# A change to a kernel

A Trainium2 kernel in raw Bass. Each change is traced through the code before it is run; then its result is given, and at the end why.

## The inputs

From the reference program:

~~~python
kernel_name = 'mk_metaformer_d1_conv_nchw256_r2_1e14a9'
~~~

The reference program's inputs, by name, type and shape:

~~~text
x: float32 [32, 128, 56, 56]
L0_conv_w: float32 [128, 128, 3, 3]
L0_conv_b: float32 [128]
L0_conv_gamma: float32 [128]
L0_conv_beta: float32 [128]
L0_ffn_attention_mask: float32 [8, 1, 1, 2048]
L0_ffn_wr: float32 [128, 1]
L0_ffn_br: float32 [1]
L0_ffn_w1: float32 [128, 512]
L0_ffn_b1: float32 [512]
L0_ffn_w2: float32 [512, 128]
L0_ffn_b2: float32 [128]
~~~

## The kernel

This version passes the check below.

~~~python
import numpy as np
import concourse.bass as bass
from concourse import mybir
from contextlib import ExitStack
C = 128
SIDE = 56
TOK = SIDE * SIDE
ROWS = 8
T = ROWS * SIDE
NCH = TOK // T
TAPS = 9
PAD = SIDE + 2
TILE = 112
NT = TOK // TILE
TPG = T // TILE
HID = 512
NB = HID // C
TOP = max(1, int(0.5 * TOK)) - 1
HALF = (NCH + 1) // 2
CAND = 16
SUB = C // CAND
SLEN = TOK // SUB
ROUNDS = 8
MR_ROWS, MR_COLS = 98, 32
EPS = 1e-5
PIECES = 3
T_SCALE = 1024.0
W_TOP = 2.0 ** 14
K_ID, K_CEN, K_STRI, K_TRIU, K_ONES, K_CAND, K_CIDX, K_MHALF, K_END = (
    0, 128, 256, 384, 416, 544, 560, 561, 561 + NT)
def constants():
    t = np.zeros((C, K_END), np.float32)
    p, q = np.arange(C)[:, None], np.arange(C)[None, :]
    t[:, K_ID:K_ID + C] = p == q
    t[:, K_CEN:K_CEN + C] = (p == q) - 1.0 / C
    t[:, K_CAND:K_CAND + CAND - 1] = p % CAND == q[:, 1:CAND]
    t[:, K_STRI:K_STRI + C] = p < q
    t[:, K_TRIU:K_TRIU + MR_COLS] = p <= q[:, :MR_COLS]
    t[:, K_ONES:K_ONES + C] = 1.0
    t[:, K_CIDX] = np.arange(C) % CAND
    t[:, K_MHALF:K_END] = -0.5
    return t
POS = 2 * NB * NCH
RELU_AT = [9, 14, 18, 22, 37, 39, 45]
TRANSPOSE_AT = [1, 3, 4, 5, 9, 10, 11]
VAR_AT = 14
STAT_AT = 23
NORM_AT = [31, 39, 47, 54, 63, 71, 76]
BASE_AT = [34, 42, 52, 58, 65, 73, 79]
ROUTER_AT = [15, 16, 17, 20, 21, 23, 27]
COUNT_AT = [35, 39, 42, 46, 50, 53, 58, 61]
MASK_AT = 66
SCAN_AT = 69
OUT_AT = [19, 24, 29, 33, 38, 45, 52]
def block_kernel(nc, consts, x_in, cw_in, cb_in, gamma_in, beta_in, wr_in, br_in, w1_in, b1_in,
                 w2_in, b2_in, out, n_img):
    f32, f32r = mybir.dt.float32, mybir.dt.float32r
    bf16, f16, i32 = mybir.dt.bfloat16, mybir.dt.float16, mybir.dt.int32
    ALU = mybir.AluOpType
    ACT = mybir.ActivationFunctionType
    AX = mybir.AxisListType
    x_v = x_in.rearrange("b c h w -> (b c) (h w)")
    out_v = out.rearrange("b c h w -> (b c) (h w)")
    y_dram = nc.dram_tensor("y_int", [n_img * C, TOK], f16).ap()
    w_dram = nc.dram_tensor("w_row", [n_img, TOK], f32).ap()
    with ExitStack() as ctx:
        def sb(name, shape, dt):
            return ctx.enter_context(nc.sbuf_tensor(name, shape, dt))
        def sem(name):
            return ctx.enter_context(nc.semaphore(name))
        kt = sb("kt", [C, K_END], f32)
        ident = kt[:, K_ID:K_ID + C]
        centre_r = sb("centre_r", [C, C], f32r)
        ones_b = sb("ones_b", [C, C], bf16)
        cwT = sb("cwT", [C, TAPS, C], bf16)
        w1_h = sb("w1_h", [C, HID], f16)
        w1_l = sb("w1_l", [C, HID], f16)
        w1_s = sb("w1_s", [C, HID], f32)
        w2_c = sb("w2_c", [C, NB, C], f32)
        b1c = sb("b1c", [C, NB], f32)
        cols = sb("cols", [C, 8], f32)
        cb_c, gamma_c, beta_c, b2_c, wr_c, br_c = (cols[:, i:i + 1] for i in range(6))
        wsel_h = sb("wsel_h", [C, 2 * C], f16)
        wsel_l = sb("wsel_l", [C, 2 * C], f16)
        wr_s = sb("wr_s", [C, 1], f32)
        norms = sb("norms", [C, 2], f32)
        roots = sb("roots", [C, 2], f32)
        up = sb("up", [C, 2], f32)
        undo = sb("undo", [C, 2], f32)
        sm = sb("sm", [C, 32], f32)
        (bound, abs_sum, bn_ve, bn_r, mean_y, bias_d) = (sm[:, i:i + 1] for i in range(6))
        half = sm[:, 6:8]
        squares = sm[:, 8:10]
        wmean = sm[:, 16:16 + TAPS]
        bn_mv = sm[:, 26:28]
        ident_b = sb("ident_b", [C, C], bf16)
        steps = sb("steps", [C, ROUNDS], f32)
        candc = sb("candc", [C, ROUNDS], f32)
        neg_b = sb("neg_b", [C, 1], f32)
        cand0 = sb("cand0", [C, 1], f32)
        alpha = sb("alpha", [C, 1], f32)
        bn_s = sb("bn_s", [C, 1], f32)
        bn_t = sb("bn_t", [C, 1], f32)
        xb = [sb(f"xb{b}", [C, TOK], f32) for b in range(2)]
        y16 = [sb(f"y16{b}", [C, TOK], f16) for b in range(2)]
        base = [sb(f"base{b}", [C, TOK], f32) for b in range(2)]
        yo = [sb(f"yo{b}", [C, TOK], f32) for b in range(2)]
        th = sb("th", [C, TOK], f16)
        tl = sb("tl", [C, TOK], f16)
        sg = [yo[b][:, 0:PAD * PAD // 2].bitcast(bf16).rearrange("p (r w) -> p r w", w=PAD) for b in range(2)]
        bnst = base[0][:, 0:n_img * NCH * 6].rearrange("p (g s) -> p g s", s=6)
        xh = [sb(f"xh{b}", [C, T], f32r) for b in range(2)]
        xl = [sb(f"xl{b}", [C, T], f32r) for b in range(2)]
        zr = [sb(f"zr{b}", [C, T], f32) for b in range(2)]
        ur = [sb(f"ur{b}", [C, T], f32) for b in range(2)]
        tr = [sb(f"tr{b}", [C, T], f32) for b in range(2)]
        hs = [sb(f"hs{b}", [C, NB, T], f32) for b in range(2)]
        cw, cwc = (o[:, TOK - C * TAPS:TOK] for o in yo)
        cwa = base[1][:, 0:C * TAPS]
        cws = base[1][:, C * TAPS:C * TAPS * 3 // 2].bitcast(bf16).rearrange("o (t i) -> o t i", i=C)
        w1_f = base[1][:, 2 * C * TAPS:2 * C * TAPS + HID]
        rows = sb("rows", [C, TOK], bf16)
        st = sb("st", [TILE, NT, 6], f32)
        stw = sb("stw", [TILE, 6, NT], f32)
        rm = sb("rm", [TILE, 2, NT], f32)
        rms = sb("rms", [NT, PIECES, 2, TILE], bf16)
        rrest = sb("rrest", [NT, 2, TILE], f32)
        wrow = sb("wrow", [NCH, T], f32)
        wse = sb("wse", [C, SLEN], f32)
        junk = sb("junk", [C, SLEN], bf16)
        wk = sb("wk", [MR_ROWS, MR_COLS], f32)
        mk = sb("mk", [MR_ROWS, 8, MR_COLS], f32)
        mks = sb("mks", [MR_ROWS, PIECES, MR_COLS], bf16)
        grest = sb("grest", [MR_ROWS, MR_COLS], f32)
        et = sb("et", [MR_COLS, MR_ROWS], f32)
        srch = sb("srch", [C, 8], f32)
        lo_c, cand_c, rowg_c, rowe_c, off_c, idx_c = (srch[:, i:i + 1] for i in range(6))
        cnt_c = sb("cnt_c", [C, 1], f16)
        cand_sel = sb("cand_sel", [C, CAND - 1], f16)
        reached = sb("reached", [C, CAND - 1], f32)
        ps = ctx.enter_context(nc.psum_tensor("ps", [C, 8, 512], f32))
        H_BANK, Y_BANK, T_BANK, BC0, BC1 = 0, 4, 5, 6, 7
        CEN_BANK, CONV_BANK = 0, 2
        ties_sb = mk[:, 2, :]
        cnt_ps = ps[:, T_BANK, 0:CAND - 1]
        off_ps = ps[0:MR_ROWS, T_BANK, T:T + 1]
        cw_loaded = sem("cw_loaded")
        kt_loaded = sem("kt_loaded")
        x0_begun = sem("x0_begun")
        params_in = sem("params_in")
        prep = sem("prep")
        prep_pool = sem("prep_pool")
        squares_ready = sem("squares_ready")
        squares_summed = sem("squares_summed")
        bound_ready = sem("bound_ready")
        bound_rooted = sem("bound_rooted")
        cw_centred = sem("cw_centred")
        abs_summed = sem("abs_summed")
        cw_signed = sem("cw_signed")
        cw_transposed = sem("cw_transposed")
        tables_ready = sem("tables_ready")
        var_bn_ready = sem("var_bn_ready")
        bn_rooted = sem("bn_rooted")
        cw_ready = sem("cw_ready")
        border_clear = sem("border_clear")
        x_in_s = [sem(f"x_in{b}") for b in range(2)]
        xh_ready = sem("xh_ready")
        split_ready = sem("split_ready")
        centred = sem("centred")
        signed = sem("signed")
        conv_done = sem("conv_done")
        y_copied = sem("y_copied")
        bn_taken = sem("bn_taken")
        y_saved = [sem(f"y_saved{b}") for b in range(2)]
        coef_ready = sem("coef_ready")
        xy_in = [[sem(f"xy_in{b}_{part}") for part in range(2)] for b in range(2)]
        relu_ready = sem("relu_ready")
        x1_ready = sem("x1_ready")
        transposed = sem("transposed")
        stats_taken = sem("stats_taken")
        stat_step = sem("stat_step")
        var_ready = sem("var_ready")
        rstd_ready = sem("rstd_ready")
        mr_ready = sem("mr_ready")
        stat_rows = sem("stat_rows")
        rms_h = sem("rms_h")
        rms_ready = sem("rms_ready")
        norm_rows_in = sem("norm_rows_in")
        bc_stats = sem("bc_stats")
        u_ready = sem("u_ready")
        t_ready = sem("t_ready")
        base_ready = sem("base_ready")
        th_ready = sem("th_ready")
        tl_ready = sem("tl_ready")
        w_done = sem("w_done")
        w_taken = sem("w_taken")
        w_saved = sem("w_saved")
        w_search_in = sem("w_search_in")
        w_mask_in = sem("w_mask_in")
        part_counts = sem("part_counts")
        counts_summed = sem("counts_summed")
        search_step = sem("search_step")
        mask_step = sem("mask_step")
        ties_ready = sem("ties_ready")
        ties_t = sem("ties_t")
        ties_copied = sem("ties_copied")
        ties_scanned = sem("ties_scanned")
        gate_ready = sem("gate_ready")
        gate_rows_in = sem("gate_rows_in")
        bc_gate = sem("bc_gate")
        h_done = sem("h_done")
        h_ready = sem("h_ready")
        y_done = sem("y_done")
        y_taken = sem("y_taken")
        gated = sem("gated")
        out_ready = sem("out_ready")
        out_saved = [sem(f"out_saved{b}") for b in range(2)]
        def wait_count(eng, semaphore, value):
            if not (isinstance(value, int) and value <= 0):
                eng.wait_ge(semaphore, value)
        def pairs(eng, body, first, last, lo, hi):
            for n in range(lo, first):
                body(n, n % 2)
            turns = (last - first) // 2
            with eng.Fori(0, turns) as k:
                body(k * 2 + first, first % 2)
                body(k * 2 + (first + 1), (first + 1) % 2)
            for n in range(first + 2 * turns, hi):
                body(n, n % 2)
        def is_int(n):
            return isinstance(n, int)
        def has(n, low=0, high=n_img):
            return not is_int(n) or low <= n < high
        def cut(t, c, size=T):
            return t[:, c * size:(c + 1) * size]
        LOW_PART_AT = [p + 1 for p in NORM_AT]
        def due(table, shift, n, b, pos):
            steps = [table] if is_int(table) else table
            found = []
            for at, m, mb in ((pos, n + shift, (b + shift) % 2), (pos + POS, n + shift - 1, (b + shift + 1) % 2)):
                if at in steps and has(m):
                    found.append((m, mb, steps.index(at)))
            return found
        def done(table, shift, n, pos):
            steps = [table] if is_int(table) else table
            if is_int(n):
                return sum((m - shift) * POS + p < n * POS + pos for m in range(n_img) for p in steps)
            return (n + shift) * len(steps) + (sum(p < pos for p in steps) - sum(p - POS >= pos for p in steps))
        MASK_STEPS = 9
        PART = (slice(0, HALF * T), slice(HALF * T, TOK))
        P1 = (1, n_img - 1)
        P2 = (3, n_img - 3)
        block = ctx.enter_context(nc.Block())
        @block.sync
        def _(sp):
            sp.dma_start(cw, cw_in.rearrange("o i h w -> o (i h w)")).then_inc(cw_loaded, 16)
            sp.dma_start(xb[0][:, 0:HALF * T], x_v[0:C, 0:HALF * T]).then_inc(x0_begun, 16)
            sp.dma_start(xb[0][:, HALF * T:TOK], x_v[0:C, HALF * T:TOK]).then_inc(x_in_s[0], 16)
            sp.dma_start(xb[1][:, :], x_v[C:2 * C, :]).then_inc(x_in_s[1], 16)
            sp.dma_start(w1_f, w1_in).then_inc(params_in, 16)
            sp.dma_start(w2_c[:, :, :], w2_in.rearrange("(n p) d -> p n d", p=C)).then_inc(params_in, 16)
            for i, p in enumerate((cb_in, gamma_in, beta_in, b2_in)):
                sp.dma_start(cols[:, i:i + 1], p.rearrange("(c a) -> c a", a=1)).then_inc(params_in, 16)
            sp.dma_start(wr_c, wr_in).then_inc(params_in, 16)
            sp.dma_start(br_c, br_in.rearrange("(a n) -> a n", a=1).to_broadcast([C, 1])).then_inc(params_in, 16)
            for j in range(NB):
                sp.dma_start(b1c[:, j:j + 1], b1_in[j * C:(j + 1) * C].rearrange("(c a) -> c a", a=1)
                             ).then_inc(params_in, 16)
            def load_x(n, b, part):
                sp.dma_start(xb[b][:, PART[part]], x_v[bass.ds(n * C, C), PART[part]]).then_inc(xy_in[b][part], 16)
            def load_y(n, b, part):
                sp.dma_start(y16[b][:, PART[part]], y_dram[bass.ds(n * C, C), PART[part]]
                             ).then_inc(xy_in[b][part], 16)
            def phase1(n, b):
                sp.wait_ge(split_ready, (n + 1) * NCH)
                if has(n + 2):
                    sp.dma_start(xb[b][:, :], x_v[bass.ds((n + 2) * C, C), :]).then_inc(x_in_s[b], 16)
                else:
                    for part in range(2):
                        load_x(n + 2 - n_img, b, part)
                sp.wait_ge(y_copied, (n + 1) * NCH)
                sp.dma_start(y_dram[bass.ds(n * C, C), :], y16[b][:, :]).then_inc(y_saved[b], 16)
            pairs(sp, phase1, 1, n_img - 2, 0, n_img)
            for b in range(2):
                sp.wait_ge(y_saved[b], 16 * (n_img // 2))
                sp.wait_ge(bn_taken, (n_img - 1 + b) * NCH)
                for part in range(2):
                    load_y(b, b, part)
            def store(n, b, part):
                sp.wait_ge(out_ready, n * NCH + (HALF, NCH)[part])
                sp.dma_start(out_v[bass.ds(n * C, C), PART[part]], yo[b][:, PART[part]]).then_inc(out_saved[b], 16)
            def phase2(n, b):
                if has(n + 2, 2):
                    sp.wait_ge(base_ready, n * NCH + HALF)
                    load_x(n + 2, b, 0)
                    load_y(n + 2, b, 0)
                if has(n - 1):
                    sp.wait_ge(gate_ready, n)
                    for s in range(PIECES):
                        sp.dma_start(rows[64 + s:65 + s, :].rearrange("a (r t) -> a r t", t=MR_COLS),
                                     mks[:, s, :]).then_inc(gate_rows_in, 16)
                if has(n + 1):
                    sp.wait_ge(rms_ready, n + 2)
                    for q in range(2):
                        for s in range(PIECES):
                            sp.dma_start(rows[32 * q + s:32 * q + s + 1, :].rearrange("a (j p) -> a j p", p=TILE),
                                         rms[:, s, q, :]).then_inc(norm_rows_in, 16)
                if has(n):
                    sp.wait_ge(w_taken, n + 1)
                    sp.dma_start(w_dram[bass.ds(n, 1), :].rearrange("a (c t) -> (a c) t", t=T),
                                 wrow[:, :]).then_inc(w_saved, 16)
                    sp.wait_ge(w_saved, (n + 1) * 16)
                    w_n = w_dram[bass.ds(n, 1), :]
                    sp.dma_start(wse[:, :], w_n.rearrange("a (s t) -> s a t", s=SUB).to_broadcast([SUB, CAND, SLEN])
                                 ).then_inc(w_search_in, 16)
                    sp.dma_start(wk[:, :], w_n.rearrange("a (r t) -> (a r) t", t=MR_COLS)).then_inc(w_mask_in, 16)
                if has(n + 2, 2):
                    sp.wait_ge(base_ready, (n + 1) * NCH)
                    load_x(n + 2, b, 1)
                    load_y(n + 2, b, 1)
                if has(n - 1):
                    store(n - 1, 1 - b, 0)
                    store(n - 1, 1 - b, 1)
            pairs(sp, phase2, *P2, -2, n_img + 1)
            for b in range(2):
                sp.wait_ge(out_saved[b], 32 * (n_img // 2))
        @block.gpsimd
        def _(pool):
            for b in range(2):
                nc.gpsimd.memset(sg[b], 0.0).then_inc(border_clear, 1)
            nc.gpsimd.memset(wsel_h[:, :], 0.0).then_inc(prep_pool, 1)
            nc.gpsimd.memset(wsel_l[:, :], 0.0).then_inc(prep_pool, 1)
            pool.wait_ge(bound_ready, 1)
            nc.gpsimd.tensor_tensor(roots[:, :], norms[:, :], half, ALU.pow).then_inc(bound_rooted, 1)
            pool.wait_ge(var_bn_ready, 1)
            nc.gpsimd.tensor_tensor(bn_r, bn_ve, kt[:, K_MHALF:K_MHALF + 1], ALU.pow).then_inc(bn_rooted, 1)
            def residual(n, b, c):
                pool.wait_ge(relu_ready, n * NCH + c + 1)
                nc.gpsimd.tensor_tensor(cut(xb[b], c), cut(xb[b], c), zr[(b + c) % 2][:, :],
                                        ALU.add).then_inc(x1_ready, 1)
            def low_part(n, b, c):
                pool.wait_ge(th_ready, n * NCH + c + 1)
                nc.gpsimd.tensor_tensor(cut(tl, c), tr[(b + c) % 2][:, :], cut(th, c),
                                        ALU.subtract).then_inc(tl_ready, 1)
            def add_base(m, b, c):
                g = m * NCH + c
                pool.wait_ge(gated, g + 1)
                pool.wait_ge(base_ready, g + 1)
                nc.gpsimd.tensor_tensor(cut(yo[b], c), cut(yo[b], c), cut(base[b], c),
                                        ALU.add).then_inc(out_ready, 1)
            def phase2(n, b):
                for pos in range(POS):
                    for m, mb, _ in due(VAR_AT + 1, 1, n, b, pos):
                        pool.wait_ge(var_ready, m + 1)
                        nc.gpsimd.tensor_tensor(rm[:, 0, :], stw[:, 5, :], kt[0:TILE, K_MHALF:K_END],
                                                ALU.pow).then_inc(rstd_ready, 1)
                    for m, mb, c in due(RELU_AT, 2, n, b, pos):
                        residual(m, mb, c)
                    for m, mb, c in due(LOW_PART_AT, 1, n, b, pos):
                        if has(m - 1):
                            pool.wait_ge(h_done, ((m - 1) * NCH + c + 1) * NB)
                            pool.wait_ge(w_done, m)
                        low_part(m, mb, c)
                    for m, mb, c in due([p + 1 for p in OUT_AT], -1, n, b, pos):
                        add_base(m, mb, c)
            pairs(pool, phase2, *P2, -2, n_img + 1)
        @block.scalar
        def _(act):
            act.dma_start(kt[:, :], consts).then_inc(kt_loaded, 16)
            act.wait_ge(cw_centred, 1)
            nc.scalar.activation(cwa, cwc, ACT.Abs, accum_out=abs_sum).then_inc(abs_summed, 1)
            nc.scalar.activation(cws, cwc.rearrange("o (i t) -> o t i", t=TAPS),
                                 ACT.Sign).then_inc(cw_signed, 1)
            for t in range(TAPS):
                act.wait_ge(cw_transposed, t + 1)
                nc.scalar.activation(cwT[:, t, :], ps[:, t % 2, 0:C // 2].bitcast(bf16),
                                     ACT.Copy).then_inc(cw_ready, 1)
            def sign(n, b, c):
                g = n * NCH + c
                act.wait_ge(centred, g + 1)
                if c == 0:
                    if has(n - 2):
                        act.wait_ge(conv_done, (n - 1) * NCH)
                    if is_int(n) and n < 2:
                        act.wait_ge(border_clear, n + 1)
                bank = CEN_BANK + (b + c) % 2
                nc.scalar.activation(sg[b][:, 1 + c * ROWS:1 + (c + 1) * ROWS, 1:1 + SIDE],
                                     ps[:, bank, 0:T].rearrange("p (r w) -> p r w", w=SIDE),
                                     ACT.Sign).then_inc(signed, 1)
            for c in range(NCH):
                sign(0, 0, c)
            def phase1(n, b):
                for c in range(NCH):
                    act.wait_ge(conv_done, n * NCH + c + 1)
                    if c == 0 and has(n - 2):
                        act.wait_ge(y_saved[b], (n - b) * 8)
                        act.wait_ge(bn_taken, (n - 1) * NCH)
                    nc.scalar.activation(cut(y16[b], c), ps[:, CONV_BANK + (b + c) % 2, 0:T],
                                         ACT.Copy).then_inc(y_copied, 1)
                    if has(n + 1):
                        sign(n + 1, 1 - b, c)
            pairs(act, phase1, 3, n_img - 1, 0, n_img)
            act.wait_ge(coef_ready, 2)
            def phase2(n, b):
                for pos in range(POS):
                    slot, j = divmod(pos, 2 * NB)
                    if j < NB and has(n):
                        g = n * NCH + slot
                        act.wait_ge(h_done, g * NB + j + 1)
                        if j == 0:
                            wait_count(act, y_done, g - 1)
                        nc.scalar.activation(hs[(b + slot) % 2][:, j, :], ps[:, H_BANK + j, 0:T],
                                             ACT.Gelu_apprx_tanh, bias=b1c[:, j:j + 1],
                                             scale=undo[:, 1:2]).then_inc(h_ready, 1)
                    if j == 2 * NB - 1 and (has(n) and slot > 0 or slot == 0 and has(n - 1)):
                        c = (slot - 1) % NCH
                        m, mb = (n, b) if slot > 0 else (n - 1, 1 - b)
                        act.wait_ge(y_done, m * NCH + c + 1)
                        if c == 0 and has(m - 2):
                            act.wait_ge(out_saved[mb], (m - mb) * 16)
                        nc.scalar.activation(cut(yo[mb], c), ps[:, Y_BANK, 0:T], ACT.Identity,
                                             bias=b2_c).then_inc(y_taken, 1)
                    for m, mb, c in due(RELU_AT, 2, n, b, pos):
                        if c in (0, HALF):
                            act.wait_ge(xy_in[mb][c // HALF], (m - mb) * 16 + 32)
                        wait_count(act, x1_ready, m * NCH + c - 1)
                        nc.scalar.activation(zr[(mb + c) % 2][:, :], cut(y16[mb], c), ACT.Relu,
                                             bias=bn_t[:, :], scale=bn_s[:, :]).then_inc(relu_ready, 1)
                    for m, mb, c in due(LOW_PART_AT, 1, n, b, pos):
                        if has(m - 1):
                            act.wait_ge(h_done, ((m - 1) * NCH + c + 1) * NB)
                            act.wait_ge(w_done, m)
                        act.wait_ge(t_ready, m * NCH + c + 1)
                        nc.scalar.activation(cut(th, c), tr[(mb + c) % 2][:, :], ACT.Copy).then_inc(th_ready, 1)
            pairs(act, phase2, *P2, -2, n_img + 1)
        @block.vector
        def _(dve):
            done = [0]
            def link(ins):
                done[0] += 1
                ins.then_inc(prep, 1)
                dve.wait_ge(prep, done[0])
            V = nc.vector
            dve.wait_ge(kt_loaded, 16)
            V.tensor_copy(ident_b[:, :], ident).then_inc(tables_ready, 1)
            V.tensor_copy(centre_r[:, :], kt[:, K_CEN:K_CEN + C]).then_inc(tables_ready, 1)
            def split(n, b, c):
                g = n * NCH + c
                if is_int(n) and n == 0:
                    if c in (0, HALF):
                        dve.wait_ge(x_in_s[0] if c else x0_begun, 16)
                elif c == 0:
                    dve.wait_ge(x_in_s[b], (n - b) * 8 + 16)
                wait_count(dve, centred, g - 1)
                V.tensor_copy(xh[(b + c) % 2][:, :], cut(xb[b], c)).then_inc(xh_ready, 1)
            def split_low(n, b, c):
                dve.wait_ge(xh_ready, n * NCH + c + 1)
                V.tensor_tensor(xl[(b + c) % 2][:, :], cut(xb[b], c), xh[(b + c) % 2][:, :].bitcast(f32),
                                ALU.subtract).then_inc(split_ready, 1)
            dve.wait_ge(cw_loaded, 16)
            link(V.tensor_reduce(wmean, cw.rearrange("o (i t) -> o t i", t=TAPS), AX.X, ALU.add))
            link(V.tensor_scalar(wmean, wmean, 1.0 / C, None, ALU.mult))
            cw3 = cw.rearrange("o (i t) -> o i t", t=TAPS)
            cwc3 = cwc.rearrange("o (i t) -> o i t", t=TAPS)
            for t in range(TAPS):
                last = V.tensor_scalar(cwc3[:, :, t], cw3[:, :, t], wmean[:, t:t + 1], -1.0, ALU.subtract, ALU.max)
            link(last)
            V.tensor_scalar(cwc, cwc, 1.0, None, ALU.min).then_inc(cw_centred, 1)
            for c in range(NCH):
                split(0, 0, c)
                split_low(0, 0, c)
            def batch_stats(n, b, c):
                g = n * NCH + c
                dve.wait_ge(y_copied, g + 1)
                V.bn_stats(bnst[:, bass.ds(g, 1), :], cut(y16[b], c)).then_inc(bn_taken, 1)
            def phase1(n, b):
                for c in range(NCH):
                    if has(n + 1):
                        split(n + 1, 1 - b, c)
                        split_low(n + 1, 1 - b, c)
                    if c:
                        batch_stats(n, b, c - 1)
                    elif has(n - 1):
                        batch_stats(n - 1, 1 - b, NCH - 1)
            phase1(0, 0)
            dve.wait_ge(params_in, 16 * N_PARAMS)
            V.tensor_copy(cand_sel[:, :], kt[:, K_CAND:K_CAND + CAND - 1])
            V.tensor_copy(ones_b[:, :], kt[:, K_ONES:K_ONES + C])
            V.memset(half, 0.5)
            V.tensor_tensor(squares[:, 0:1], wr_c, wr_c, ALU.mult)
            link(V.tensor_tensor(w1_s[:, :], w1_f, w1_f, ALU.mult))
            V.tensor_reduce(squares[:, 1:2], w1_s[:, :], AX.X, ALU.add).then_inc(squares_ready, 1)
            phase1(1, 1)
            dve.wait_ge(squares_summed, 1)
            link(V.tensor_scalar(norms[:, :], ps[:, BC0, 0:2], float(C), 1e-30, ALU.mult, ALU.add))
            V.tensor_scalar(norms[:, 1:2], norms[:, 1:2], 1.0 / C, None, ALU.mult).then_inc(bound_ready, 1)
            phase1(2, 0)
            dve.wait_ge(bound_rooted, 1)
            link(V.tensor_scalar(undo[:, :].bitcast(i32), roots[:, :].bitcast(i32), 0x7F800000, None,
                                 ALU.bitwise_and))
            link(V.tensor_scalar(undo[:, :], undo[:, :], 1.0 / W_TOP, None, ALU.mult))
            link(V.reciprocal(up[:, :], undo[:, :]))
            V.tensor_scalar(undo[:, :], undo[:, :], 1.0 / T_SCALE, None, ALU.mult)
            V.tensor_scalar(w1_s[:, :], w1_f, up[:, 1:2], None, ALU.mult)
            link(V.tensor_scalar(wr_s[:, :], wr_c, up[:, 0:1], None, ALU.mult))
            dve.wait_ge(prep_pool, 2)
            V.tensor_copy(w1_h[:, :], w1_s[:, :])
            link(V.tensor_copy(wsel_h[:, C:C + 1], wr_s[:, :]))
            V.tensor_tensor(w1_l[:, :], w1_s[:, :], w1_h[:, :], ALU.subtract)
            link(V.tensor_tensor(wsel_l[:, C:C + 1], wr_s[:, :], wsel_h[:, C:C + 1], ALU.subtract))
            link(V.scalar_tensor_tensor(lo_c, br_c, -1.0, br_c, ALU.mult, ALU.max))
            link(V.tensor_tensor(bound, roots[:, 0:1], lo_c, ALU.add))
            link(V.tensor_scalar(bound.bitcast(i32), bound.bitcast(i32), 0x7F800000, None, ALU.bitwise_and))
            link(V.tensor_scalar(neg_b[:, :], bound, -2.0, None, ALU.mult))
            for r in range(ROUNDS):
                last = V.tensor_scalar(steps[:, r:r + 1], neg_b[:, :], -2.0 / CAND ** (r + 1), None, ALU.mult)
            link(last)
            link(V.tensor_scalar(candc[:, :], steps[:, :], kt[:, K_CIDX:K_CIDX + 1], None, ALU.mult))
            link(V.tensor_tensor(cand0[:, :], neg_b[:, :], candc[:, 0:1], ALU.add))
            pairs(dve, phase1, 3, n_img - 1, 3, n_img)
            batch_stats(n_img - 1, (n_img - 1) % 2, NCH - 1)
            dve.wait_ge(bn_taken, n_img * NCH)
            link(V.bn_aggr(bn_mv, bnst[:, :, :]))
            dve.wait_ge(abs_summed, 1)
            link(V.tensor_scalar(alpha[:, :], abs_sum, 1.0 / (C * TAPS), None, ALU.mult))
            link(V.scalar_tensor_tensor(mean_y, bn_mv[:, 0:1], alpha[:, :], cb_c, ALU.mult, ALU.add))
            link(V.tensor_scalar(bn_ve, bn_mv[:, 1:2], alpha[:, :], alpha[:, :], ALU.mult, ALU.mult))
            V.tensor_scalar(bn_ve, bn_ve, EPS, None, ALU.add).then_inc(var_bn_ready, 1)
            link(V.tensor_tensor(bias_d, cb_c, mean_y, ALU.subtract))
            dve.wait_ge(bn_rooted, 1)
            link(V.tensor_tensor(bn_r, bn_r, gamma_c, ALU.mult))
            V.tensor_tensor(bn_s[:, :], bn_r, alpha[:, :], ALU.mult).then_inc(coef_ready, 1)
            V.scalar_tensor_tensor(bn_t[:, :], bias_d, bn_r, beta_c, ALU.mult, ALU.add).then_inc(coef_ready, 1)
            def tile_stats(m, c):
                dve.wait_ge(transposed, m * NCH + c + 1)
                for i in range(TPG):
                    last = V.bn_stats(st[:, c * TPG + i, :], ps[0:TILE, BC0 + c % 2, i * C:(i + 1) * C])
                last.then_inc(stats_taken, 1)
            STAT_STEPS = 6
            mean2, dif, m2sum, sq, var_c, ve_c = (stw[:, i, :] for i in range(6))
            def link_stat(ins, m, j):
                ins.then_inc(stat_step, 1)
                dve.wait_ge(stat_step, m * STAT_STEPS + j)
            def token_variance(m):
                dve.wait_ge(stats_taken, (m + 1) * NCH)
                V.tensor_tensor(mean2, st[:, :, 1], st[:, :, 4], ALU.add)
                link_stat(V.tensor_tensor(dif, st[:, :, 1], st[:, :, 4], ALU.subtract), m, 1)
                V.tensor_tensor(m2sum, st[:, :, 2], st[:, :, 5], ALU.add)
                link_stat(V.tensor_tensor(sq, dif, dif, ALU.mult), m, 2)
                link_stat(V.scalar_tensor_tensor(var_c, sq, C / 4.0, m2sum, ALU.mult, ALU.add), m, 3)
                V.tensor_scalar(ve_c, var_c, 1.0 / C / T_SCALE ** 2, EPS / T_SCALE ** 2, ALU.mult,
                                ALU.add).then_inc(var_ready, 1)
            def mean_over_std(m):
                dve.wait_ge(rstd_ready, m + 1)
                V.scalar_tensor_tensor(rm[:, 1, :], mean2, 0.5, rm[:, 0, :], ALU.mult, ALU.mult).then_inc(mr_ready, 1)
            def split_stats(m):
                dve.wait_ge(stat_rows, m + 1)
                src = ps[0:NT, BC0, 0:2 * C].rearrange("j (q p) -> j q p", q=2)[:, :, 0:TILE]
                link_stat(V.tensor_copy(rms[:, 0, :, :], src), m, 4)
                link_stat(V.tensor_tensor(rrest[:, :, :], src, rms[:, 0, :, :], ALU.subtract), m, 5)
                link_stat(V.tensor_copy(rms[:, 1, :, :], rrest[:, :, :]), m, 6)
                V.tensor_tensor(rms[:, 2, :, :], rrest[:, :, :], rms[:, 1, :, :], ALU.subtract).then_inc(rms_ready, 1)
            def scale_tokens(m, b, c):
                g = m * NCH + c
                ring = (b + c) % 2
                dve.wait_ge(bc_stats, 2 * g + 1)
                V.tensor_tensor(ur[ring][:, :], cut(xb[b], c), ps[:, BC0, 0:T], ALU.mult).then_inc(u_ready, 1)
            def centre_tokens(m, b, c):
                g = m * NCH + c
                ring = (b + c) % 2
                dve.wait_ge(bc_stats, 2 * g + 2)
                dve.wait_ge(u_ready, g + 1)
                wait_count(dve, th_ready, g - 1)
                wait_count(dve, tl_ready, g - 1)
                V.tensor_tensor(tr[ring][:, :], ur[ring][:, :], ps[:, BC1, 0:T], ALU.subtract).then_inc(t_ready, 1)
            def token_base(m, b, c):
                g = m * NCH + c
                ring = (b + c) % 2
                dve.wait_ge(t_ready, g + 1)
                if has(m - 2):
                    dve.wait_ge(out_ready, (m - 2) * NCH + c + 1)
                V.scalar_tensor_tensor(cut(base[b], c), tr[ring][:, :], 1.0 / T_SCALE, cut(xb[b], c), ALU.mult,
                                       ALU.add).then_inc(base_ready, 1)
            def take_router(n):
                dve.wait_ge(w_done, n + 1)
                if has(n - 1):
                    dve.wait_ge(w_saved, n * 16)
                V.tensor_scalar(wrow[:, :], ps[0:NCH, T_BANK, 0:T], undo[0:NCH, 0:1], br_c[0:NCH, :],
                                ALU.mult, ALU.add).then_inc(w_taken, 1)
            SEARCH_STEPS = 3 * ROUNDS - 1
            def count_above(n, r):
                if r == 0:
                    dve.wait_ge(w_search_in, (n + 1) * 16)
                else:
                    dve.wait_ge(search_step, n * SEARCH_STEPS + 3 * r)
                with nc.allow_low_precision(reason="integers up to SLEN"):
                    V.tensor_scalar(junk[:, :], wse[:, :], cand0[:, :] if r == 0 else cand_c, None, ALU.is_ge,
                                    ALU.add, accum_out=cnt_c[:, :]).then_inc(part_counts, 1)
            def choose(n, r):
                dve.wait_ge(counts_summed, n * ROUNDS + r + 1)
                V.tensor_scalar(reached[:, :], cnt_ps, float(TOP), None, ALU.is_ge, ALU.add,
                                accum_out=idx_c).then_inc(search_step, 1)
            def raise_end(n, r):
                dve.wait_ge(search_step, n * SEARCH_STEPS + 3 * r + 1)
                V.tensor_scalar(lo_c, idx_c, steps[:, r:r + 1], neg_b[:, :] if r == 0 else lo_c,
                                ALU.mult, ALU.add).then_inc(search_step, 1)
            def next_candidate(n, r):
                dve.wait_ge(search_step, n * SEARCH_STEPS + 3 * r + 2)
                if r + 1 < ROUNDS:
                    V.tensor_scalar(cand_c, lo_c, candc[:, r + 1:r + 2], None, ALU.add).then_inc(search_step, 1)
            above, at_least, ties, keep, chosen, gate = (mk[:, i, :] for i in range(6))
            R = slice(0, MR_ROWS)
            def link_mask(ins, n, j):
                ins.then_inc(mask_step, 1)
                dve.wait_ge(mask_step, n * MASK_STEPS + j)
            def find_ties(n):
                dve.wait_ge(w_mask_in, (n + 1) * 16)
                V.tensor_scalar(at_least, wk[:, :], lo_c[R, :], 0.0, ALU.subtract, ALU.is_ge)
                link_mask(V.tensor_scalar(above, wk[:, :], lo_c[R, :], steps[R, ROUNDS - 1:ROUNDS],
                                          ALU.subtract, ALU.is_ge), n, 1)
                link_mask(V.tensor_tensor(ties, at_least, above, ALU.subtract), n, 2)
                V.tensor_reduce(rowg_c[R, :], above, AX.X, ALU.add)
                V.tensor_reduce(rowe_c[R, :], ties, AX.X, ALU.add).then_inc(ties_ready, 1)
            def copy_ties(n):
                dve.wait_ge(ties_t, n + 1)
                V.tensor_copy(et[:, :], ps[0:MR_COLS, T_BANK, 0:MR_ROWS])
                V.tensor_copy(off_c[R, :], off_ps).then_inc(ties_copied, 1)
            def gates(n):
                dve.wait_ge(ties_scanned, n + 1)
                dve.wait_ge(ties_copied, n + 1)
                link_mask(V.tensor_scalar(keep, ps[R, T_BANK, C:C + MR_COLS], off_c[R, :], float(TOP),
                                          ALU.add, ALU.is_le), n, 3)
                link_mask(V.tensor_tensor(keep, keep, ties, ALU.mult), n, 4)
                link_mask(V.tensor_tensor(chosen, above, keep, ALU.add), n, 5)
                link_mask(V.tensor_tensor(gate, chosen, wk[:, :], ALU.mult), n, 6)
                link_mask(V.tensor_copy(mks[:, 0, :], gate), n, 7)
                link_mask(V.tensor_tensor(grest[:, :], gate, mks[:, 0, :], ALU.subtract), n, 8)
                link_mask(V.tensor_copy(mks[:, 1, :], grest[:, :]), n, 9)
                V.tensor_tensor(mks[:, 2, :], grest[:, :], mks[:, 1, :], ALU.subtract).then_inc(gate_ready, 1)
            def apply_gate(m, b, c):
                g = m * NCH + c
                dve.wait_ge(bc_gate, g + 1)
                dve.wait_ge(y_taken, g + 1)
                V.tensor_tensor(cut(yo[b], c), cut(yo[b], c), ps[:, BC1, 0:T], ALU.mult).then_inc(gated, 1)
            def phase2(n, b):
                for pos in range(POS):
                    at = (n, b, pos)
                    rounds = due(COUNT_AT, 0, *at)
                    for m, mb, r in rounds:
                        choose(m, r)
                    for m, mb, _ in due(COUNT_AT[0] - 1, 0, *at):
                        count_above(m, 0)
                    for m, mb, _ in due(MASK_AT, 0, *at):
                        copy_ties(m)
                    for m, mb, _ in due(SCAN_AT, 0, *at):
                        gates(m)
                    for m, mb, c in due(TRANSPOSE_AT, 1, *at):
                        tile_stats(m, c)
                    for m, mb, c in due(NORM_AT, 1, *at):
                        scale_tokens(m, mb, c)
                    for m, mb, r in rounds:
                        raise_end(m, r)
                    for m, mb, c in due([p + 1 for p in NORM_AT], 1, *at):
                        centre_tokens(m, mb, c)
                    for m, mb, _ in due(STAT_AT - 1, 1, *at):
                        mean_over_std(m)
                    for m, mb, c in due(OUT_AT, -1, *at):
                        apply_gate(m, mb, c)
                    for m, mb, r in rounds:
                        next_candidate(m, r)
                    for m, mb, _ in due(ROUTER_AT[-1] + 1, 0, *at):
                        take_router(m)
                    for m, mb, _ in due(VAR_AT, 1, *at):
                        token_variance(m)
                    for m, mb, _ in due(STAT_AT, 1, *at):
                        split_stats(m)
                    for m, mb, c in due(BASE_AT, 1, *at):
                        token_base(m, mb, c)
                    for m, mb, r in rounds:
                        if r + 1 < ROUNDS:
                            count_above(m, r + 1)
                        else:
                            find_ties(m)
            pairs(dve, phase2, *P2, -1, n_img + 1)
        @block.tensor
        def _(pe):
            M = nc.tensor.matmul
            pe.wait_ge(tables_ready, 2)
            pe.wait_ge(cw_signed, 1)
            for t in range(TAPS):
                wait_count(pe, cw_ready, t - 1)
                nc.tensor.transpose(ps[:, t % 2, 0:C // 2].bitcast(bf16), cws[:, t, :],
                                    ident_b[:, :]).then_inc(cw_transposed, 1)
            pe.wait_ge(cw_ready, TAPS)
            def centre(n, b, c):
                g = n * NCH + c
                pe.wait_ge(split_ready, g + 1)
                wait_count(pe, signed, g - 1)
                bank = ps[:, CEN_BANK + (b + c) % 2, 0:T]
                M(bank, centre_r[:, :], xh[(b + c) % 2][:, :], start=True, stop=False)
                M(bank, centre_r[:, :], xl[(b + c) % 2][:, :], start=False, stop=True).then_inc(centred, 1)
            def conv(n, b, c):
                g = n * NCH + c
                pe.wait_ge(signed, n * NCH + min(c + 2, NCH))
                wait_count(pe, y_copied, g - 1)
                bank = ps[:, CONV_BANK + (b + c) % 2, 0:T].rearrange("p (r w) -> p r w", w=SIDE)
                for t in range(TAPS):
                    dy, dx = divmod(t, 3)
                    last = M(bank, cwT[:, t, :], sg[b][:, c * ROWS + dy:c * ROWS + dy + ROWS, dx:dx + SIDE],
                             start=t == 0, stop=t == TAPS - 1)
                last.then_inc(conv_done, 1)
            for c in range(NCH):
                centre(0, 0, c)
            def phase1(n, b):
                for c in range(NCH):
                    conv(n, b, c)
                    if has(n + 1):
                        centre(n + 1, 1 - b, c)
            phase1(0, 0)
            pe.wait_ge(squares_ready, 1)
            M(ps[:, BC0, 0:2], kt[:, K_ONES:K_ONES + C], squares, start=True, stop=True).then_inc(squares_summed, 1)
            pairs(pe, phase1, *P1, 1, n_img)
            pe.wait_ge(y_copied, n_img * NCH)
            pe.wait_ge(bn_taken, n_img * NCH)
            def transposes(m, b, c, n, pos):
                pe.wait_ge(x1_ready, m * NCH + c + 1)
                wait_count(pe, t_ready if c % 2 else u_ready, done(NORM_AT, 1, n, pos))
                if c % 2:
                    wait_count(pe, gated, done(OUT_AT, -1, n, pos))
                if c > 1:
                    pe.wait_ge(stats_taken, m * NCH + c - 1)
                for i in range(TPG):
                    lo = c * T + i * TILE
                    last = nc.tensor.transpose(ps[0:TILE, BC0 + c % 2, i * C:(i + 1) * C], xb[b][:, lo:lo + TILE], ident)
                last.then_inc(transposed, 1)
            def router(n, b, c):
                pe.wait_ge(tl_ready, n * NCH + c + 1)
                if c == 0 and has(n - 1):
                    pe.wait_ge(mask_step, (n - 1) * MASK_STEPS + 3)
                bank = ps[:, T_BANK, 0:T]
                for i, (w, t) in enumerate(((wsel_h, th), (wsel_h, tl), (wsel_l, th))):
                    last = M(bank, w[:, C - c:2 * C - c], cut(t, c), start=c == 0 and i == 0,
                             stop=c == NCH - 1 and i == 2)
                if c == NCH - 1:
                    last.then_inc(w_done, 1)
            def rows_of_stats(m, n, pos):
                pe.wait_ge(mr_ready, m + 1)
                wait_count(pe, u_ready, done(NORM_AT, 1, n, pos))
                for q in range(2):
                    last = nc.tensor.transpose(ps[0:NT, BC0, q * C:q * C + TILE], rm[:, q, :],
                                               ident[0:TILE, 0:TILE])
                last.then_inc(stat_rows, 1)
            def spread_stats(m, b, c, n, pos):
                g = m * NCH + c
                if c == 0:
                    pe.wait_ge(norm_rows_in, (m + 1) * 2 * PIECES * 16)
                wait_count(pe, u_ready, g)
                wait_count(pe, stats_taken, done(TRANSPOSE_AT, 1, n, pos + 1))
                wait_count(pe, rms_ready, done(STAT_AT, 1, n, pos + 1))
                M(ps[:, BC0, 0:T], ones_b[0:PIECES, :], cut(rows[0:PIECES, :], c), start=True, stop=True).then_inc(bc_stats, 1)
                wait_count(pe, t_ready, g)
                wait_count(pe, gated, done(OUT_AT, -1, n, pos + 1))
                M(ps[:, BC1, 0:T], ones_b[32:32 + PIECES, :], cut(rows[32:32 + PIECES, :], c), start=True, stop=True).then_inc(bc_stats, 1)
            def spread_gates(m, b, c, n, pos):
                g = m * NCH + c
                if c == 0:
                    pe.wait_ge(gate_rows_in, (m + 1) * PIECES * 16)
                wait_count(pe, gated, g)
                wait_count(pe, t_ready, done(NORM_AT, 1, n, pos))
                wait_count(pe, stats_taken, done(TRANSPOSE_AT, 1, n, pos + 1))
                M(ps[:, BC1, 0:T], ones_b[64:64 + PIECES, :], cut(rows[64:64 + PIECES, :], c), start=True, stop=True).then_inc(bc_gate, 1)
            def hidden(n, b, c, j):
                g = n * NCH + c
                if j == 0:
                    pe.wait_ge(tl_ready, g + 1)
                wait_count(pe, h_ready, (g - 1) * NB + j + 1)
                bank = ps[:, H_BANK + j, 0:T]
                blk = slice(j * C, (j + 1) * C)
                M(bank, w1_h[:, blk], cut(th, c), start=True, stop=False)
                M(bank, w1_h[:, blk], cut(tl, c), start=False, stop=False)
                M(bank, w1_l[:, blk], cut(th, c), start=False, stop=True).then_inc(h_done, 1)
            def output(n, b, c, j):
                g = n * NCH + c
                if j == 0:
                    wait_count(pe, y_taken, g)
                first, final = j == 0, j == NB - 1
                bank = ps[:, Y_BANK, 0:T]
                pe.wait_ge(h_ready, g * NB + j + 1)
                last = M(bank, w2_c[:, j, :], hs[(b + c) % 2][:, j, :], start=first, stop=final)
                if j == NB - 1:
                    last.then_inc(y_done, 1)
            def sum_counts(n, r):
                pe.wait_ge(part_counts, n * ROUNDS + r + 1)
                if r == 0:
                    pe.wait_ge(w_taken, n + 1)
                M(cnt_ps, cnt_c[:, :].to_broadcast([C, C]), cand_sel[:, :], start=True,
                  stop=True).then_inc(counts_summed, 1)
            def transpose_ties(n):
                pe.wait_ge(ties_ready, n + 1)
                R = slice(0, MR_ROWS)
                nc.tensor.transpose(ps[0:MR_COLS, T_BANK, 0:MR_ROWS], ties_sb, ident[R, R])
                M(off_ps, kt[R, K_ONES:K_ONES + MR_ROWS], rowg_c[R, :], start=True, stop=False)
                M(off_ps, kt[R, K_STRI:K_STRI + MR_ROWS], rowe_c[R, :], start=False, stop=True).then_inc(ties_t, 1)
            def scan_ties(n):
                pe.wait_ge(ties_copied, n + 1)
                M(ps[0:MR_ROWS, T_BANK, C:C + MR_COLS], et[:, :], kt[0:MR_COLS, K_TRIU:K_TRIU + MR_COLS],
                  start=True, stop=True).then_inc(ties_scanned, 1)
            def phase2(n, b):
                for pos in range(POS):
                    c, j = divmod(pos, 2 * NB)
                    if j < NB and has(n):
                        hidden(n, b, c, j)
                    if j >= NB and c > 0 and has(n):
                        output(n, b, c - 1, j - NB)
                    if j >= NB and c == 0 and has(n - 1):
                        output(n - 1, 1 - b, NCH - 1, j - NB)
                    at = (n, b, pos)
                    for m, mb, c in due(TRANSPOSE_AT, 1, *at):
                        transposes(m, mb, c, n, pos)
                    for m, mb, c in due(ROUTER_AT, 0, *at):
                        router(m, mb, c)
                    for m, mb, r in due(COUNT_AT, 0, *at):
                        sum_counts(m, r)
                    for m, mb, _ in due(MASK_AT, 0, *at):
                        transpose_ties(m)
                    for m, mb, _ in due(SCAN_AT, 0, *at):
                        scan_ties(m)
                    for m, mb, _ in due(STAT_AT, 1, *at):
                        rows_of_stats(m, n, pos)
                    for m, mb, c in due(OUT_AT, -1, *at):
                        spread_gates(m, mb, c, n, pos)
                    for m, mb, c in due(NORM_AT, 1, *at):
                        spread_stats(m, mb, c, n, pos)
            pairs(pe, phase2, *P2, -1, n_img + 1)
N_PARAMS = 12
_INS = ["x", "L0_conv_w", "L0_conv_b", "L0_conv_gamma", "L0_conv_beta", "L0_ffn_wr", "L0_ffn_br",
        "L0_ffn_w1", "L0_ffn_b1", "L0_ffn_w2", "L0_ffn_b2"]
def kernel(**inputs):
    import concourse.bacc as _bacc
    from concourse.bass_utils import run_bass_kernel_spmd as _run
    nc = _bacc.Bacc("TRN2", target_bir_lowering=False, num_devices=1)
    arrays = {"consts": constants()}
    for name in _INS:
        arrays[name] = np.ascontiguousarray(inputs[name])
    args = [nc.dram_tensor(name, a.shape, mybir.dt.from_np(a.dtype), kind="ExternalInput").ap()
            for name, a in arrays.items()]
    shape = arrays["x"].shape
    args.append(nc.dram_tensor("result", shape, mybir.dt.float32, kind="ExternalOutput").ap())
    block_kernel(nc, *args, shape[0])
    r = _run(nc, [arrays], core_ids=[0])
    return r.results[0]["result"]
~~~

## The check

Each version is built for the chip and then run in the instruction-level simulator with its race detector on. The run must end, and the outputs must be finite and agree with the reference within bounds. A version can fail by a data race, a semaphore race, a deadlock, NaN or inf, wrong values, a read of memory that it has not written, or a refusal by the build. The simulator fills memory that was never written with NaN and refuses most reads of bytes that still belong to an earlier tile.

## Change 1, to the kernel above

~~~diff
--- before.py
+++ after.py
@@ -98,6 +98,7 @@
         candc = sb("candc", [C, ROUNDS], f32)
         neg_b = sb("neg_b", [C, 1], f32)
         cand0 = sb("cand0", [C, 1], f32)
+        gap = sb("gap", [1, 1], f32)
         alpha = sb("alpha", [C, 1], f32)
         bn_s = sb("bn_s", [C, 1], f32)
         bn_t = sb("bn_t", [C, 1], f32)
@@ -175,7 +176,7 @@
         coef_ready = sem("coef_ready")
         xy_in = [[sem(f"xy_in{b}_{part}") for part in range(2)] for b in range(2)]
         relu_ready = sem("relu_ready")
-        x1_ready = sem("x1_ready")
+        x1_ready = [sem(f"x1_ready{i}") for i in range(2)]
         transposed = sem("transposed")
         stats_taken = sem("stats_taken")
         stat_step = sem("stat_step")
@@ -218,6 +219,9 @@
         def wait_count(eng, semaphore, value):
             if not (isinstance(value, int) and value <= 0):
                 eng.wait_ge(semaphore, value)
+        def await_x1(eng, n, b, c):
+            wait_count(eng, x1_ready[(b + c) % 2], ((n - b) * NCH // 2 + (b * NCH + c) // 2 + 1) * 16
+                       if is_int(n) else (n - b) * NCH * 8 + ((b * NCH + c) // 2 + 1) * 16)
         def pairs(eng, body, first, last, lo, hi):
             for n in range(lo, first):
                 body(n, n % 2)
@@ -328,6 +332,7 @@
         def _(pool):
             for b in range(2):
                 nc.gpsimd.memset(sg[b], 0.0).then_inc(border_clear, 1)
+            nc.gpsimd.memset(gap[:, :], 0.0)
             nc.gpsimd.memset(wsel_h[:, :], 0.0).then_inc(prep_pool, 1)
             nc.gpsimd.memset(wsel_l[:, :], 0.0).then_inc(prep_pool, 1)
             pool.wait_ge(bound_ready, 1)
@@ -336,8 +341,9 @@
             nc.gpsimd.tensor_tensor(bn_r, bn_ve, kt[:, K_MHALF:K_MHALF + 1], ALU.pow).then_inc(bn_rooted, 1)
             def residual(n, b, c):
                 pool.wait_ge(relu_ready, n * NCH + c + 1)
-                nc.gpsimd.tensor_tensor(cut(xb[b], c), cut(xb[b], c), zr[(b + c) % 2][:, :],
-                                        ALU.add).then_inc(x1_ready, 1)
+                nc.gpsimd.tensor_tensor(gap[:, :], gap[:, :], gap[:, :], ALU.add)
+                nc.gpsimd.dma_start(cut(xb[b], c), zr[(b + c) % 2][:, :],
+                                    accum_op=ALU.add).then_inc(x1_ready[(b + c) % 2], 16)
             def low_part(n, b, c):
                 pool.wait_ge(th_ready, n * NCH + c + 1)
                 nc.gpsimd.tensor_tensor(cut(tl, c), tr[(b + c) % 2][:, :], cut(th, c),
@@ -423,7 +429,7 @@
                     for m, mb, c in due(RELU_AT, 2, n, b, pos):
                         if c in (0, HALF):
                             act.wait_ge(xy_in[mb][c // HALF], (m - mb) * 16 + 32)
-                        wait_count(act, x1_ready, m * NCH + c - 1)
+                        await_x1(act, m, mb, c - 2)
                         nc.scalar.activation(zr[(mb + c) % 2][:, :], cut(y16[mb], c), ACT.Relu,
                                              bias=bn_t[:, :], scale=bn_s[:, :]).then_inc(relu_ready, 1)
                     for m, mb, c in due(LOW_PART_AT, 1, n, b, pos):
@@ -723,7 +729,7 @@
             pe.wait_ge(y_copied, n_img * NCH)
             pe.wait_ge(bn_taken, n_img * NCH)
             def transposes(m, b, c, n, pos):
-                pe.wait_ge(x1_ready, m * NCH + c + 1)
+                await_x1(pe, m, b, c)
                 wait_count(pe, t_ready if c % 2 else u_ready, done(NORM_AT, 1, n, pos))
                 if c % 2:
                     wait_count(pe, gated, done(OUT_AT, -1, n, pos))
~~~

### Trace

1. The hunks, in order.
 - `gap`, a new [1, 1] f32 SBUF tensor on partition 0.
 - `x1_ready` becomes two semaphores, indexed by `(b + c) % 2`.
 - `await_x1` computes a threshold in units of 16.
 - Pool memsets `gap` after the two `sg` memsets.
 - `residual` now adds `gap` to itself, then issues an accumulating DMA from `zr[ring]` into `cut(xb[b], c)`, with +16.
 - ACT's wait before it writes `zr` becomes `await_x1(act, m, mb, c - 2)`.
 - PE's wait in `transposes` becomes `await_x1(pe, m, b, c)`.

2. Space. The large tensors are `xb`, `base` and `yo` at 25088 bytes each, `y16` and the `th`/`tl` pair at 12544 each, `hs` at 14336, five rings at 3584 each, and `rows` at 6272. With the weights and small tiles the total is near 165 KiB, against about 208 KiB usable. `gap` adds 4 bytes and there is one more semaphore. This closes.

3. Is the DMA legal? Source and destination are both f32 in SBUF, [128, 448], and `T` is 448. The Trainium skill's DMA page ties per-element accumulate to the GpSimd path, and this DMA is issued from `nc.gpsimd`. It has no cast and no PSUM operand, and each destination element is named once. Each row is 1792 contiguous bytes, or 448 elements. Legal.

4. Does the threshold count correctly? With g = 7n + c, the parity of g equals that of n + c, hence `(b + c) % 2`. The increments on that semaphore up to g number g//2 + 1.
 - n=0, b=0, c=0: 0 + 0 + 1 gives 16 on semaphore 0. c=1 gives 16 on semaphore 1. c=6 gives 3 + 1, so 64.
 - n=1, b=1, c=0: g=7, semaphore 1, (7)//2 + 1 = 4, so 64. The DMAs on semaphore 1 are g = 1, 3, 5, 7, which is four.
 - n=2, c=0: 2·7//2 + 0 + 1 = 8, and g = 0, 2, ..., 14 is eight.
 - Symbolic n: `(n - b) * NCH * 8` is 16·(n-b)·7/2, the same number.
 This closes for the first, middle and last trips.

5. Do negative c values break it? ACT passes `c - 2`.
 - n=0, c=0: (-2)//2 + 1 = 0, so `wait_count` skips.
 - n=0, c=1: (-1)//2 + 1 = 0, also skipped; Python's `%` gives parity 1.
 - n=1, c=0: g-2 = 5, (7-2)//2 + 1 = 3, so 48 on semaphore (1-2)%2 = 1. The DMAs are g = 1, 3, 5, which is three.
 - n=2, c=1: g-2 = 13, 7 + (-1)//2 + 1 = 7, and g = 1, ..., 13 is seven.
 All agree.

6. Can two DMAs in flight share one semaphore and fill each other's count? The DMA page warns of exactly that. DMA g is issued after `pool.wait_ge(relu_ready, g + 1)`. ACT raises `relu_ready` to g+1 only after its wait for DMA g-2 in full. So DMA g starts after g-2 has landed, and g-1 is on the other semaphore. One is in flight per semaphore, so no intermediate count can satisfy a wait.

7. Is `zr` overwritten while the DMA reads it? `zr[ring]` is rewritten by chunk g+2, behind the wait for DMA g. Its producer is ACT's Relu, waited through `relu_ready`. Closed in both directions.

8. Who else touches `xb[b]`?
 - Before: ACT waits for `xy_in` at c = 0 and c = 4, with target `(m - mb) * 16 + 32`. This covers both the x and the y load of that part, and Pool inherits it through `relu_ready`. `HALF` = 4 falls on a chunk border.
 - After: PE reads each chunk behind `await_x1`.
 - DVE's `scale_tokens` waits only for `bc_stats`. The chain back is `norm_rows_in`, `rms_ready`, `stat_rows`, `mr_ready`, `rstd_ready`, `var_ready`, then `stats_taken` for all seven chunks, `transposed`, and PE's seven waits. Every DMA of image m has landed by then. `token_base` follows `t_ready`, later still.
 - The next load into the buffer waits for `base_ready`, which lies behind the same chain. The `y16` reload likewise lies behind Relu.
 No unordered reader or writer of `xb` is left.

9. Can two accumulates collide? DMA g-1 and DMA g may overlap in time, but they write disjoint 448-column chunks, and so do the rest of the image. The rule about an accumulate beside another access of the same bytes is met.

10. Did another access lean on Pool completing the add? `low_part` waits for `th_ready` plus its earlier conditions, and `add_base` waits for `gated` and `base_ready`. Neither reads `xb`, so neither needs the DMA on Pool's side.

11. The `gap` instruction. The memset precedes the `wsel` memsets. DVE waits for `prep_pool` at 2 before it later raises `var_bn_ready`, which Pool waits on. So the first `gap` add comes well after the memset, and its bytes are 0.0, so no NaN arises.
 Is `gap` at chunk 1 ordered after `gap` at chunk 0? At n = -2 nothing waits between them for Pool's own completion: `relu_ready` at 2 depends only on ACT, and the first DMA is not waited for there. On DVE the code guards such pairs, for example `dve.wait_ge(u_ready, g + 1)`. For Pool the skill's GPSIMD page says core k starts instruction N+1 when it has finished its share of N, and puts the hazard where a different core wrote the bytes. `gap` lies on partition 0 alone, served by core 0 in both instructions. By that statement the pair is in order. The race detector may treat Pool as strictly as DVE, and the printed lines do not settle that. The value feeds no output.

12. Does the `gap` add between the wait and the DMA weaken the wait? `pool.wait_ge` comes first in Pool's stream. The DMA page places semaphore waits on the issuing sequencer before dispatch, so the DMA remains behind the wait.

13. Deadlock? ACT for chunk g waits on DMA g-2, which needs Relu g-2, already issued. PE waits on DMA g, which needs Relu g. The old thresholds `m * NCH + c - 1` and `m * NCH + c + 1` express the same dependencies. No cycle is added.

14. Weighing. Counts, one-in-flight use, `zr` reuse and the transitive protection of `xb` all close. The riskiest new access is the DMA into `cut(xb[b], c)`, closed by `await_x1(pe, m, b, c)` and the statistics chain. The one substantial doubt is the unguarded in-place repeat on `gap`, a possible data race if the detector ignores same-core order on Pool. The forecast is a narrow pass.

Verdict before the run: it passes the check (chance of passing: 57 in 100).

### Result

The version failed with a data race.

~~~text
RaceCondition: Single-core race (core 0)
READ(gap) without proper synchronization with prior op WRITE(gap) which is Pool instruction #13, but this READ is only synchronized with Pool instructions through #12.
Prior Instruction I-454 :  PL TensorTensor wait:S[relu_ready]>=1 out=[dt.float32@gap_set:[[1, 1], [1, 1]]] in=[dt.float32@gap_set:[[1, 1], [1, 1]], dt.float32@gap_set:[[1, 1], [1, 1]]] op=AluOpType.add 
Current Instruction I-457 :  PL TensorTensor wait:S[relu_ready]>=2 out=[dt.float32@gap_set:[[1, 1], [1, 1]]] in=[dt.float32@gap_set:[[1, 1], [1, 1]], dt.float32@gap_set:[[1, 1], [1, 1]]] op=AluOpType.add 
~~~

## Trying a fix

Step 11 raised this pair. The read at I-457 (`relu_ready` at 2) lacks order behind the write at I-454 (`relu_ready` at 1), Pool instruction #13; coverage ends at #12. A counted completion wait before the DMA orders every later `gap` add and that DMA.

~~~diff
--- before.py
+++ after.py
@@ -177,4 +177,5 @@
         xy_in = [[sem(f"xy_in{b}_{part}") for part in range(2)] for b in range(2)]
         relu_ready = sem("relu_ready")
+        gap_ready = sem("gap_ready")
         x1_ready = [sem(f"x1_ready{i}") for i in range(2)]
         transposed = sem("transposed")
@@ -342,5 +343,6 @@
             def residual(n, b, c):
                 pool.wait_ge(relu_ready, n * NCH + c + 1)
-                nc.gpsimd.tensor_tensor(gap[:, :], gap[:, :], gap[:, :], ALU.add)
+                nc.gpsimd.tensor_tensor(gap[:, :], gap[:, :], gap[:, :], ALU.add).then_inc(gap_ready, 1)
+                pool.wait_ge(gap_ready, n * NCH + c + 1)
                 nc.gpsimd.dma_start(cut(xb[b], c), zr[(b + c) % 2][:, :],
                                     accum_op=ALU.add).then_inc(x1_ready[(b + c) % 2], 16)
~~~

Residuals run once each in chunk order, so after chunk g the count is g + 1, in unrolled and looped trips alike. Pool waits for that before the DMA, so the next `gap` add follows a completed write, and no increment can overtake the wait. One semaphore is added and no deadlock edge to another engine. The remaining risk is a fault around the accumulating DMA that this early race hid; the trace's chains for `zr` and `xb` speak against one. Chance of passing: 77 in 100.

The patched version passed the check.

The run confirms that counting the `gap` adds removes the reported race, and the check found no second fault behind it; the patched version was not run on a chip. The patch cures the reported race by real order. `pool.wait_ge(gap_ready, n * NCH + c + 1)` also holds the DMA behind an add whose result it does not read, so their overlap is given up. The memset of `gap` needed no mending here.

## Why change 1 failed

The deciding rule comes from the message: program order on Pool alone does not order a read after an earlier write. Before the change `residual` needed no such order, because its inputs came from the loads of `xb` and from ACT's Relu, both awaited through `relu_ready`.

On a chip, both adds start at partition 0 and touch one partition, so the same Q7 core serves them. The Trainium skill's GPSIMD page places the hazard between different cores, and is narrower than the message here. The code also makes a stale read harmless: `gap` is memset to 0.0, is only ever added to itself and feeds no output. Only the checker objects; the chip case is not run.

The trace in hindsight. Step 11 failed: it raised this pair but did not find it to be a fault. It noted that "nothing waits between them for Pool's own completion", then closed the pair with "By that statement the pair is in order" and left the detector's view unsettled. The forecast then leaned on the same-core account of the chip also satisfying the race detector. The printed code pointed the other way: DVE guards its same-engine read of `ur` with `dve.wait_ge(u_ready, g + 1)`, and orders dependent steps through `link`. Step 14 rightly called this the one substantial doubt but still forecast a pass.

Step 2's listed sizes are right, counted per pair of buffers, but its total is high: the listed tensors with the weights and small tiles come to about 158 KiB rather than 165. That changes nothing.

The trace named no second fault, and the pass of the patched version showed none. The counts of steps 4 and 5 and the one-in-flight argument of step 6 hold.

To carry over. When a change adds a Pool instruction that reads what an earlier Pool instruction wrote, look for an increment on the writer, or on a Pool compute instruction after it, and a path from it to a wait before the reader, or for an explicit drain between the two. The memset of `gap` had no increment of its own, and the message does not report it; the `wsel` memsets after it raise `prep_pool`. The same-core account on the GPSIMD page does not satisfy the race detector.
